# A change to a kernel

A Trainium2 kernel in raw Bass. Each change is traced through the code before it is run; then its result is given, and at the end why.

## The inputs

From the reference program:

~~~python
kernel_name = 'mk_vit_tower_d1_tok_img1024_r4_a1b711'
~~~

The reference program's inputs, by name, type and shape:

~~~text
x: float32 [16, 512, 256, 4]
L0_tok_weight: float32 [256, 4]
L0_tok_weighted_sum: float32 [256, 256]
L0_attn_wq: float32 [256, 1024]
L0_attn_wk: float32 [256, 1024]
L0_attn_wv: float32 [256, 1024]
L0_attn_wo: float32 [1024, 256]
L0_attn_proj: float32 [64, 64]
L0_attn_w1: float32 [256, 1024]
L0_attn_b1: float32 [1024]
L0_attn_w2: float32 [1024, 256]
L0_attn_b2: float32 [256]
L0_attn_g1: float32 [256]
L0_attn_beta1: float32 [256]
L0_attn_g2: float32 [256]
L0_attn_beta2: float32 [256]
L0_ffn_gate_w: float32 [9, 256]
L0_ffn_dyn_gate_w: float32 [8, 128, 256]
L0_ffn_dyn_up_w: float32 [8, 128, 256]
L0_ffn_dyn_down_w: float32 [8, 256, 128]
L0_ffn_sh_gate_w: float32 [1, 512, 256]
L0_ffn_sh_up_w: float32 [1, 512, 256]
L0_ffn_sh_down_w: float32 [1, 256, 512]
~~~

## The kernel

This version passes the check below. Parts that the changes do not touch are left out, as marked.

~~~python
import math
from contextlib import ExitStack
import concourse.bass as bass
from concourse import mybir
F32 = mybir.dt.float32
F16 = mybir.dt.float16
U32 = mybir.dt.uint32
ALU = mybir.AluOpType
ACT = mybir.ActivationFunctionType
AX = mybir.AxisListType
P = 128
T = 512
SEQS = 16
D = 256
DT = D // P
XK = 8
HEADS = 16
DH = 64
QT = HEADS * DH // P
VW = DH + 1
CH = 4
# ... lines 22 to 35 left out
TOK_SCALE = 256.0
V_SCALE = 64.0
WO_SCALE = 64.0
PHI_DOWN = 16.0
QK_SCALE = 1 / PHI_DOWN
def count(i, per, k):
    return i * per + k
def units(u, per, k):
    return count(u[0], 2 * per, u[1] * per + k)
def after(u, n):
# ... lines 46 to 48 left out
def exp_ln_tables(nc, act):
    act.add_instruction(mybir.InstLoadActFuncSet(name=nc.get_next_instruction_name(), act_func_set_id=EXP_LN_SET))
# ... lines 51 to 60 left out
def attention_phase(nc, io, w1_w, w2_w, mlp_loaded):
    with ExitStack() as ctx:
        def sb(name, shape, dt=F32):
            return ctx.enter_context(nc.sbuf_tensor(name, [P, *shape], dt))
        def sem(name):
            return ctx.enter_context(nc.semaphore(name))
# ... lines 67 to 77 left out
        with ExitStack() as pre:
            def tmp(name, shape, dt=F32):
                return pre.enter_context(nc.sbuf_tensor(name, [P, *shape], dt))
# ... lines 81 to 96 left out
            qk_hi = pre.enter_context(nc.semaphore("qk_hi"))
# ... lines 98 to 102 left out
            with nc.Block() as block:
# ... lines 104 to 136 left out
                def _(act):
                    act.dma_start(wqkT[:, 0:QT, :], io["wqT"].rearrange("(t p) n -> p t n", p=P)).then_inc(proj_loaded, 16)
                    act.dma_start(wqkT[:, QT:2 * QT, :], io["wkT"].rearrange("(t p) n -> p t n", p=P)).then_inc(proj_loaded, 16)
                    for k in range(XK):
# ... lines 141 to 143 left out
                        nc.scalar.activation(qk_h[:, k % DT, qk_cols(k)], ps[k % 2][:, :], ACT.Copy,
                                             scale=QK_SCALE).then_inc(qk_hi, 1)
# ... lines 146 to 197 left out
        def bank(name, dt=F32):
            return ctx.enter_context(nc.psum_tensor(name, [P, 2048 // (4 if dt == F32 else 2)], dt))
# ... lines 200 to 363 left out
        def _(sp):
# ... lines 365 to 370 left out
            def rows(name, u):
                return io[name][u[0], :, :, u[1] * HALF:(u[1] + 1) * HALF].rearrange("t p n -> p t n")
# ... lines 373 to 381 left out
            def clear_slots(e):
                rows = io["slot_dram"][e * SLOTS:(e + 1) * SLOTS, :].rearrange("(p n) w -> p n w", p=P)
# ... lines 384 to 422 left out
        def _(pe):
# ... lines 424 to 427 left out
            def half(u):
# ... lines 429 to 487 left out
            def scores(i, c, q):
# ... lines 489 to 493 left out
                for k, h in enumerate(quad_heads(q)):
                    rows = slice(DH * (h % 2), DH * (h % 2) + DH)
# ... lines 496 to 565 left out
        def _(act):
            exp_ln_tables(nc, act)
            def split(u, k):
                act.wait_ge(x_loaded[k], units(u, 16, 16))
                if some(units(u, XS, k + 1 - XS)):
                    act.wait_ge(tok_done, units(u, XS, k + 1 - XS))
                nc.scalar.activation(xh[:, k, :, :], xs[:, k, :, :], ACT.Copy).then_inc(xh_ready, 1)
            def h(u):
# ... lines 574 to 577 left out
                nc.scalar.activation(hT[:, :, :], pM[:, :].rearrange("p (m n) -> p m n", m=DT), ACT.Copy,
                                     scale=1 / TOK_SCALE).then_inc(h_ready, 1)
# ... lines 580 to 602 left out
            def features(w, n, bank_no, before):
# ... lines 604 to 607 left out
                nc.scalar.activation(rz[:, s, :, :], pF[bank_no][:, :].rearrange("p (b n) -> p b n", b=2), ACT.Relu,
                                     scale=-PHI_DOWN).then_inc(z_read, 1)
# ... lines 610 to 614 left out
            def values(w, n, bank_no, before):
                c, eight = 2 * w[1] + n // 2, n % 2
                act.wait_ge(v_done, units(w, VALS, n + 1))
                nc.scalar.activation(vh[:, c, 8 * eight:8 * eight + 8, 0:DH],
                                     pF[bank_no][:, :].rearrange("p (h e) -> p h e", e=DH), ACT.Copy,
                                     scale=1 / V_SCALE).then_inc(vh_ready, 1)
# ... lines 621 to 657 left out
        def _(ve):
# ... lines 659 to 748 left out
            def sums(i, c, g):
# ... lines 750 to 753 left out
                if c == 0:
# ... lines 755 to 759 left out
                    for b in range(2):
                        rows = slice(b * DH, (b + 1) * DH)
                        nc.vector.tensor_copy(kvacc[rows, pairs, b, :], found[rows, :, b, :]).then_inc(kva_ready, 1)
                else:
# ... lines 764 to 766 left out
                    for b in range(2):
                        rows = slice(b * DH, (b + 1) * DH)
# ... lines 769 to 773 left out
        def _(gp):
# ... lines 775 to 777 left out
            def split(u, k):
                gp.wait_ge(xh_ready, units(u, XS, k + 1))
                if some(units(u, XS, k + 1 - XS)):
                    gp.wait_ge(tok_done, units(u, XS, k + 1 - XS))
                nc.gpsimd.tensor_tensor(xl[:, k, :, :], xs[:, k, :, :], xh[:, k, :, :], ALU.subtract).then_inc(xl_ready, 1)
# ... lines 783 to 788 left out
            def scores_split(i, c, q):
                if q % 2 == 0:
                    gp.wait_ge(sh_ready, count(i, 16, 4 * c + q + 1))
                    nc.gpsimd.tensor_tensor(sl[:, q, :, :], sm[:, 0, :, :], sh[:, q, :, :],
                                            ALU.subtract).then_inc(sl_ready[0], 1)
            def outputs_split(i, c, g):
                n = 4 * c + g
                gp.wait_ge(oh_ready, count(i, 16, n + 1))
                nc.gpsimd.tensor_tensor(ol[:, n % 2, :], on[:, n % 2, :, :].rearrange("p a b -> p (a b)"),
                                        oh[:, n % 2, :], ALU.subtract).then_inc(ol_ready, 1)
            def sums_split(i, c, g):
# ... lines 800 to 802 left out
                nc.gpsimd.tensor_tensor(kvl[:, pairs, :, :], kvacc[:, pairs, :, :], kvh[:, pairs, :, :],
                                        ALU.subtract).then_inc(kvl_ready, 1)
            run(gp, dict(split=split, phi=phi, scores_split=scores_split, outputs_split=outputs_split,
                         sums_split=sums_split))
FT = 8
EXPERTS = 8
SLOTS = 1280
TILES = SLOTS // P
TOP = 4
ST = 4
TOKENS = SEQS * T
DUMMIES = P
W1_SCALE = 64.0
W2_SCALE = 64.0
# ... lines 817 to 828 stand in the diff
        def sem(name):
            return ctx.enter_context(nc.semaphore(name))
        w1_h, w1_l = sb("w1_h", [DT, FT * P], F16), sb("w1_l", [DT, FT * P], F16)
        w2_h, w2_l = sb("w2_h", [FT, D], F16), sb("w2_l", [FT, D], F16)
        sg_h, sg_l = sb("sg_h", [DT, 2 * ST * P], F16), sb("sg_l", [DT, 2 * ST * P], F16)
        sd_h, sd_l = sb("sd_h", [ST, D], F16), sb("sd_l", [ST, D], F16)
        gw_h, gw_l = sb("gw_h", [DT, EXPERTS + 1], F16), sb("gw_l", [DT, EXPERTS + 1], F16)
# ... lines 836 to 846 left out
        carry = sb("carry", [EXPERTS])
# ... lines 848 to 856 left out
        with ExitStack() as pre:
            def tmp(name, shape, dt=F32):
                return pre.enter_context(nc.sbuf_tensor(name, [P, *shape], dt))
# ... lines 860 to 924 left out
        gz = sb("gz", [4, T])
        gh, gl = sb("gh", [FT, T], F16), sb("gl", [FT, T], F16)
# ... lines 927 to 940 left out
        rw, m0, rank = sb("rw", [CH, EXPERTS]), sb("m0", [CH, EXPERTS]), sb("rank", [CH, EXPERTS])
        m16 = sb("m16", [CH, EXPERTS], F16)
# ... lines 943 to 945 left out
        def bank(name):
            return ctx.enter_context(nc.psum_tensor(name, [P, 512], F32))
        pW = [bank("pW0"), bank("pW1")]
# ... lines 949 to 954 stand in the diff
             "var2_done", "rs2_step", "tn2_ready", "n2h_ready", "n2l_ready")]
        (w1_done, gz_ready, gh_ready, gl_even, gl_odd, hx_added, w2_done, ht_ready, st3_ready, mv3_ready,
         rs3_step, xn_ready, xnh_ready, xnl_ready) = [sem(n) for n in (
             "w1_done", "gz_ready", "gh_ready", "gl_even", "gl_odd", "hx_added", "w2_done", "ht_ready", "st3_ready",
             "mv3_ready", "rs3_step", "xn_ready", "xnh_ready", "xnl_ready")]
        (lg_done, lg_ready, xt_done, xf_ready, gu_done, sz_ready, az_ready, ah_ready,
         al_ready, down_done, ob_ready, ob_stored) = [sem(n) for n in (
             "lg_done", "lg_ready", "xt_done", "xf_ready", "gu_done", "sz_ready",
             "az_ready", "ah_ready", "al_ready", "down_done", "ob_ready", "ob_stored")]
        (route, route_exp, mask_ready, cum_done, cum_read, routed, rows_sent, pads_zeroed) = [sem(n) for n in (
            "route", "route_exp", "mask_ready", "cum_done", "cum_read", "routed", "rows_sent", "pads_zeroed")]
        passed = sem("passed2")
        def run(engine, s):
            def body(i, before, after):
# ... lines 969 to 986 left out
                if before:
                    s["gate_up"](i - 1, after, (0,))
                if after:
                    s["shift2"](i + 1)
                if before:
                    s["gate_up"](i - 1, after, (1,))
                s["norm3"](i)
# ... lines 994 to 1010 stand in the diff
            s["scale2"](0)
            s["shift2"](0)
# ... lines 1013 to 1015 left out
                body(i, True, True)
            body(SEQS - 2, True, True)
# ... lines 1018 to 1023 stand in the diff
            return type(i) is int and i == 0
        block = ctx.enter_context(nc.Block())
        @block.sync
        def _(sp):
# ... lines 1028 to 1031 left out
            def store_out(i):
                rows = io["out"][0:TOKENS, :].rearrange("(s c p) n -> s p c n", c=CH, p=P)
                sp.wait_ge(ob_ready, count(i, CH, CH))
                sp.dma_start(rows[i], ob[:, :, :]).then_inc(ob_stored, 16)
            load(1)
            load(2)
            load(3)
            store_out(0)
            for i in range(2, SEQS - 2):
# ... lines 1041 to 1046 stand in the diff
        @block.tensor
        def _(pe):
            def three(out, wh, wl, mh, ml, first, last):
                pe.matmul(out, wh, mh, start=first, stop=False, skip_group_check=True)
                pe.matmul(out, wl, mh, start=False, stop=False, skip_group_check=True)
                return pe.matmul(out, wh, ml, start=False, stop=last, skip_group_check=True)
# ... lines 1053 to 1065 stand in the diff
                mm.then_inc(var2_done, 1)
            def w1(i, before, js):
                if js[0] == 0:
                    pe.wait_ge(n2h_ready, count(i, DT, DT))
                    pe.wait_ge(n2l_ready, count(i, DT, DT))
                for j in js:
                    if j >= 2:
                        pe.wait_ge(gz_ready, count(i, FT, j - 1))
                    elif not (type(i) is int and i < 2):
                        pe.wait_ge(az_ready, count(i, ST, -ST))
# ... lines 1076 to 1080 left out
            def w2(i, js):
# ... lines 1082 to 1094 left out
                for j in js:
                    pe.wait_ge(gh_ready, count(i, FT, j + 1))
                    pe.wait_ge(gl_odd if j % 2 else gl_even, count(i, FT // 2, j // 2 + 1))
# ... lines 1098 to 1101 left out
                if js[-1] == FT - 1:
                    mm.then_inc(w2_done, 1)
            def gate_up(i, after, js):
                if js[0] == 0:
                    pe.wait_ge(xf_ready, count(i, 2, 2))
                for j in js:
                    g, u = (pW[0], pW[1]) if j % 2 == 0 else (pA[0], pA[1])
                    if j >= 2:
                        pe.wait_ge(az_ready, count(i, ST, j - 1))
                    elif j == 0 and after is not None:
                        pe.wait_ge(gz_ready, count(i + 1, FT, FT))
                    elif j == 0:
                        pe.wait_ge(gz_ready, FT * SEQS)
                    elif after:
# ... lines 1116 to 1122 stand in the diff
                            mm = three(out[:, :], sg_h[:, t, cols], sg_l[:, t, cols], xnh[:, t, :], xnl[:, t, :],
                                       t == 0, t == DT - 1)
                        mm.then_inc(gu_done, 1)
            def down(i, ks):
                pe.wait_ge(ht_ready, 2 * SEQS if i == SEQS - 1 else count(i + 1, 2, 2))
                for k in ks:
                    pe.wait_ge(ah_ready, count(i, ST, k + 1))
                    pe.wait_ge(al_ready, count(i, ST, k + 1))
                    for c in range(CH):
                        toks = slice(c * P, (c + 1) * P)
                        mm = three(pY[c % 2][:, c // 2 * D:(c // 2 + 1) * D], ah[:, k, toks], al[:, k, toks],
                                   sd_h[:, k, :], sd_l[:, k, :], k == 0 and c < 2, k == ST - 1)
                if ks[-1] == ST - 1:
                    mm.then_inc(down_done, 1)
            def logits(i):
# ... lines 1138 to 1143 stand in the diff
                    for t in range(DT):
# ... lines 1145 to 1159 stand in the diff
                            w = (part * DT + t) * 2 + c
                            words = slice((part * DT + t) * P // 2, (part * DT + t + 1) * P // 2)
                            mm = pe.transpose(bank16[:, w * P:(w + 1) * P],
                                              xt[:, i % XT, 2 * half + c, words].bitcast(F16), ident16[:, :])
# ... lines 1164 to 1173 stand in the diff
                        first = False
                    if c < CH:
                        mm = pe.matmul(out, upto16[:, :], m16[:, c, :], start=first, stop=True, skip_group_check=True)
                        first = False
                mm.then_inc(cum_done, 1)
            def nothing(i, *rest):
                pass
# ... lines 1181 to 1190 stand in the diff
                for m in range(DT):
# ... lines 1192 to 1204 stand in the diff
                    act.wait_ge(tn2_ready, count(i, DT, 0))
                nc.scalar.activation(rs2[:, :], ln2[:, :], ACT.Exp, scale=-0.5).then_inc(rs2_step, 1)
            def shift2(i):
                for m in range(DT):
                    act.wait_ge(tn2_ready, count(i, DT, m + 1))
                    if not at_start(i):
                        act.wait_ge(w1_done, count(i, FT, 0))
                    nc.scalar.activation(n2h[:, m, :], tn2[:, m, :], ACT.Identity,
                                         bias=vecs[:, 1, m:m + 1]).then_inc(n2h_ready, 1)
            def w1(i, before, js):
                for j in js:
                    act.wait_ge(w1_done, count(i, FT, j + 1))
                    if j >= 4 or not at_start(i):
# ... lines 1218 to 1223 stand in the diff
                    act.wait_ge(ob_ready, count(i, CH, -CH))
                for b in range(2):
# ... lines 1226 to 1231 stand in the diff
                if i > 0:
                    act.wait_ge(xn_ready, count(i, CH, 0))
                nc.scalar.activation(rs3[:, :], ln3[:, :], ACT.Exp, scale=-0.5).then_inc(rs3_step, 1)
            def norm3(i):
# ... lines 1236 to 1238 left out
                for half in range(2):
                    act.wait_ge(xn_ready, count(i, CH, 2 * half + 2))
                    nc.scalar.activation(xt[:, i % XT, 2 * half:2 * half + 2, 0:D // 2].bitcast(F16),
                                         xn[:, 2 * half:2 * half + 2, :], ACT.Copy).then_inc(xnh_ready, 1)
            def gate_up(i, after, js):
                for j in js:
                    g = pW[0] if j % 2 == 0 else pA[0]
                    act.wait_ge(gu_done, count(i, 2 * ST, 2 * j + 1))
                    if j >= 2 or not at_start(i):
                        act.wait_ge(az_ready, count(i, ST, j - 1))
                    nc.scalar.activation(sz[:, j % 2, :], g[:, :], ACT.Silu, scale=1 / SH_SCALE).then_inc(sz_ready, 1)
            def logits(i):
                act.wait_ge(lg_done, count(i, 1, 1))
                if not at_start(i):
# ... lines 1253 to 1278 stand in the diff
            def centre2(i):
                ve.wait_ge(mean2_done, count(i, 1, 1))
                if not at_start(i):
                    ve.wait_ge(tn2_ready, count(i, DT, 0))
                for m in range(DT):
                    nc.vector.tensor_tensor(xc2[:, m, :], x1[:, m, :], pA[0][:, :], ALU.subtract).then_inc(xc2_ready, 1)
            def scale2(i):
                ve.wait_ge(rs2_step, count(i, 2, 2))
                ve.wait_ge(xc2_ready, count(i, DT, DT))
# ... lines 1288 to 1290 left out
                for m in range(DT):
                    nc.vector.scalar_tensor_tensor(tn2[:, m, :], xc2[:, m, :], vecs[:, 0, m:m + 1], rs2[:, :],
                                                   ALU.mult, ALU.mult).then_inc(tn2_ready, 1)
            def shift2(i):
                for m in range(DT):
                    ve.wait_ge(tn2_ready, count(i, DT, m + 1))
                    ve.wait_ge(n2h_ready, count(i, DT, m + 1))
                    nc.vector.scalar_tensor_tensor(n2l[:, m, :], tn2[:, m, :], vecs[:, 1, m:m + 1], n2h[:, m, :],
                                                   ALU.add, ALU.subtract).then_inc(n2l_ready, 1)
            def w1(i, before, js):
# ... lines 1301 to 1313 stand in the diff
                    ve.wait_ge(xn_ready, count(i, CH, 0))
                for b in range(2):
                    ve.wait_ge(ht_ready, count(i, 2, b + 1))
# ... lines 1317 to 1321 left out
            def norm3(i):
# ... lines 1323 to 1327 left out
                for c in range(CH):
                    nc.vector.tensor_scalar(xn[:, c, :], ht[:, i % 2, c, :], mv3[:, c, 0:1], rs3[:, c:c + 1],
                                            ALU.subtract, ALU.mult).then_inc(xn_ready, 1)
            def gate_up(i, after, js):
                for j in js:
                    u = pW[1] if j % 2 == 0 else pA[1]
                    ve.wait_ge(gu_done, count(i, 2 * ST, 2 * j + 2))
                    ve.wait_ge(sz_ready, count(i, ST, j + 1))
                    if j >= 2 or not at_start(i):
                        ve.wait_ge(al_ready, count(i, ST, j - 1))
                    nc.vector.scalar_tensor_tensor(az[:, j % 2, :], u[:, :], 1 / SH_SCALE, sz[:, j % 2, :],
                                                   ALU.mult, ALU.mult).then_inc(az_ready, 1)
                    ve.wait_ge(az_ready, count(i, ST, j + 1))
# ... lines 1341 to 1348 stand in the diff
                ve.wait_ge(routed, count(i, 1, 1))
                ve.wait_ge(ht_ready, count(i, 2, 2))
                if not at_start(i):
                    ve.wait_ge(ob_stored, count(i, 16, 0))
                ve.wait_ge(down_done, count(i, 1, 1))
                for c in range(CH):
                    nc.vector.scalar_tensor_tensor(ob[:, c, :], pY[c % 2][:, c // 2 * D:(c // 2 + 1) * D], w8[:, c:c + 1],
                                                   ht[:, i % 2, c, :],
                                                   ALU.mult, ALU.add).then_inc(ob_ready, 1)
            def flat(t):
                return t[:, :, :].rearrange("p c e -> p (c e)")
            def routing(i, lo, hi):
                E = EXPERTS
                state = [0]
                def link(make):
                    state[0] += 1
                    if lo < state[0] <= hi:
                        make().then_inc(route, 1)
                        ve.wait_ge(route, count(i, ROUTE_STEPS, state[0]))
# ... lines 1368 to 1380 left out
                lead, ex, cprev, su, mu, mf, t1, t2, gd = few
# ... lines 1382 to 1408 left out
                link(lambda: V.scalar_tensor_tensor(t2[:, :, :], rank[:, :, :], TOP - 0.5, t2[:, :, :],
                                                    ALU.is_lt, ALU.mult))
                link(lambda: V.tensor_tensor(rw[:, :, :], mu[:, :, :], t2[:, :, :], ALU.mult))
                link(lambda: V.tensor_reduce(s1[:, :], rw[:, :, :], AX.X, ALU.add))
                link(lambda: V.reciprocal(r1_[:, :], s1[:, :]))
                link(lambda: V.tensor_tensor(rw[:, :, :], rw[:, :, :], per_chunk(r1_), ALU.mult))
                link(lambda: V.tensor_scalar(m0[:, :, :], rw[:, :, :], 0.0, None, ALU.is_gt))
                assert state[0] == MASK_AFTER
# ... lines 1417 to 1425 stand in the diff
                    ve.wait_ge(cum_read, count(i, 1, 1))
                link(lambda: V.tensor_scalar(t2[:, :, :], mf[:, :, :], 1.0, 1e30, ALU.subtract, ALU.mult))
                link(lambda: V.tensor_tensor(ml9[:, :, 0:E], lg[:, :, 0:E], mf[:, :, :], ALU.mult))
                link(lambda: V.tensor_tensor(ml9[:, :, 0:E], ml9[:, :, 0:E], t2[:, :, :], ALU.add))
                link(lambda: V.tensor_copy(ml9[:, :, E], lg[:, :, E]))
                link(lambda: V.tensor_reduce(mx[:, :], ml9[:, :, :], AX.X, ALU.max))
                link(lambda: V.tensor_tensor(ml9[:, :, :], ml9[:, :, :], mx[:, :].unsqueeze(2).broadcast_to([P, CH, E + 1]),
# ... lines 1433 to 1459 left out
                if hi == ROUTE_STEPS:
                    if i >= 1:
                        ve.wait_ge(rows_sent, count(i, 16 * CH * TOP, 0))
                    V.scalar_tensor_tensor(slot_u[:, :, :], slot_f[:, :, :], -1.0, far[:, :, :],
                                           ALU.add, ALU.add).then_inc(routed, 1)
                assert state[0] == ROUTE_STEPS, state
            def logits(i):
# ... lines 1467 to 1480 stand in the diff
                gp.wait_ge(x0_in, count(i, 16, 16))
                gp.wait_ge(at_in, count(i, 16, 16))
                if not at_start(i):
                    gp.wait_ge(xc2_ready, count(i, DT, 0))
                    gp.wait_ge(mean2_done, count(i, 1, 0))
                    gp.wait_ge(hx_ready, count(i, DT, 0))
                for m in range(DT):
                    nc.gpsimd.tensor_tensor(x1[:, m, :], x0b[:, m, :], atb[:, m, :], ALU.add).then_inc(x1_ready, 1)
            def w1(i, before, js):
                for j in (j for j in js if j % 2 == 0):
                    gp.wait_ge(gh_ready, count(i, FT, j + 1))
                    nc.gpsimd.tensor_tensor(gl[:, j, :], gz[:, j % 4, :], gh[:, j, :], ALU.subtract).then_inc(gl_even, 1)
                    if before and not (type(i) is int and i < 2):
                        send(i - 2, *((1, (2,)), (1, (3,)), (2, (0,)), (2, (1,)))[j // 2])
            def sums(i):
# ... lines 1496 to 1499 left out
                for m in range(DT):
                    nc.gpsimd.tensor_tensor(hx[:, m, :], hb[:, m, :], x1[:, m, :], ALU.add).then_inc(hx_ready, 1)
            def gate_up(i, after, js):
# ... lines 1503 to 1507 left out
            def low3(i, half):
                gp.wait_ge(xnh_ready, count(i, 2, half + 1))
                if half == 0 and i >= XT:
                    gp.wait_ge(rows_sent, count(i - XT + 1, 16 * CH * TOP, 0))
                    gp.wait_ge(xt_done, count(i - XT, 2, 2))
                rows_ = xt[:, i % XT, 2 * half:2 * half + 2, :]
                nc.gpsimd.tensor_tensor(rows_[:, :, D // 2:D].bitcast(F16), xn[:, 2 * half:2 * half + 2, :],
                                        rows_[:, :, 0:D // 2].bitcast(F16), ALU.subtract).then_inc(xnl_ready, 1)
            def rows_ahead(i):
# ... lines 1517 to 1531 left out
            def nothing(i, *rest):
# ... lines 1533 to 1536 left out
            def counts(i):
                pass
            def down(i, ks):
# ... lines 1540 to 1551 left out
            def w2(i, js):
                if js[0] > 0 and not (type(i) is int and i < 2):
                    send(i - 2, 2, (2, 3))
                    send(i - 2, 3, range(TOP))
            def mean2(i):
                if type(i) is int and i < 2:
# ... lines 1558 to 1577 stand in the diff
        def sem(name):
            return ctx.enter_context(nc.semaphore(name))
# ... lines 1580 to 1587 stand in the diff
        ah, al = sb("ah3", [2, 2 * P], F16), sb("al3", [2, 2 * P], F16)
        yb = sb("yb", [4, D])
        pT = [bank("pT3a"), bank("pT3b")]
# ... lines 1591 to 1598 stand in the diff
        d_done, y_ready = sem("d_done"), sem("y_ready")
        added = [sem(f"added{n}") for n in range(4)]
        passed = sem("passed")
        ALL = EXPERTS * GROUPS
        def landed(engine, n):
            engine.wait_ge(added[n % 4], 16 * (n // 4 + 1))
        block = ctx.enter_context(nc.Block())
        @block.sync
        def _(sp):
            def rows(g):
                e, part = g // GROUPS, g % GROUPS
                if g >= RING:
                    landed(sp, 2 * (g - RING))
                    landed(sp, 2 * (g - RING) + 1)
                table = io["slot_dram"][e * SLOTS:(e + 1) * SLOTS, :].rearrange("(p n) w -> p n w", p=P)
                sp.dma_start(xg[:, g % RING, :, :], table[:, 2 * part:2 * part + 2, :]).then_inc(rows_in[g % RING], 16)
            def weights(e):
# ... lines 1616 to 1630 stand in the diff
            def three(out, wh_, wl_, mh, ml, first, last):
                pe.matmul(out, wh_, mh, start=first, stop=False, skip_group_check=True)
                pe.matmul(out, wl_, mh, start=False, stop=False, skip_group_check=True)
                return pe.matmul(out, wh_, ml, start=False, stop=last, skip_group_check=True)
            def turn(g):
                pe.wait_ge(rows_in[g % RING], 16 * (g // RING + 1))
                if g >= 2:
                    pe.wait_ge(xf_ready, g - 1)
# ... lines 1639 to 1645 left out
            def gate_up(g):
                e = g // GROUPS
                if g % GROUPS == 0:
                    pe.wait_ge(wh_ready, e + 1)
                    pe.wait_ge(wl_ready, e + 1)
                pe.wait_ge(xf_ready, g + 1)
                if g >= 2:
                    pe.wait_ge(az_ready, g - 1)
# ... lines 1654 to 1659 left out
            def down(g):
# ... lines 1661 to 1681 left out
        def _(act):
            def split(e):
                act.wait_ge(w_in[e % 2], 16 * (e // 2 + 1))
                if e >= 2:
                    act.wait_ge(d_done, (e - 1) * GROUPS)
                nc.scalar.activation(wh[:, e % 2, :], wf[:, e % 2, :], ACT.Copy, scale=DYN_SCALE).then_inc(wh_ready, 1)
            def silu(g):
                act.wait_ge(gu_done, g + 1)
                if g >= 2:
                    act.wait_ge(az_ready, g - 1)
                nc.scalar.activation(sz[:, g % 2, :], pG[g % 2][:, 0:2 * P], ACT.Silu,
                                     scale=1 / DYN_SCALE).then_inc(sz_ready, 1)
            def weigh(g):
                act.wait_ge(d_done, g + 1)
                for b in range(2):
                    n, w = 2 * g + b, ROW_W + g // GROUPS
                    if n >= 4:
# ... lines 1699 to 1705 stand in the diff
                silu(g)
                if g > 0:
# ... lines 1708 to 1710 left out
        def _(ve):
            def split(e):
                ve.wait_ge(wh_ready, e + 1)
                nc.vector.scalar_tensor_tensor(wl[:, e % 2, :], wf[:, e % 2, :], DYN_SCALE, wh[:, e % 2, :],
                                               ALU.mult, ALU.subtract).then_inc(wl_ready, 1)
            def features(g):
# ... lines 1717 to 1719 left out
                nc.vector.tensor_copy(xf[:, g % 2, :, :], pT[g % 2][:, :].bitcast(F16).rearrange(
                    "p (w n) -> p w n", n=2 * P)).then_inc(xf_ready, 1)
            def hidden(g):
                s = g % 2
                ve.wait_ge(sz_ready, g + 1)
                nc.vector.scalar_tensor_tensor(az[:, s, :], pG[s][:, 2 * P:], 1 / DYN_SCALE, sz[:, s, :],
                                               ALU.mult, ALU.mult).then_inc(az_ready, 1)
                ve.wait_ge(az_ready, g + 1)
                if g >= 2:
                    ve.wait_ge(d_done, g - 1)
# ... lines 1730 to 1736 stand in the diff
                    features(g + 1)
                if g % GROUPS == 1 and g // GROUPS + 1 < EXPERTS:
                    split(g // GROUPS + 1)
                hidden(g)
        @block.gpsimd
        def _(gp):
            identity(nc, gp, ident[:, :], made, 0)
            for n in range(2 * ALL):
# ... lines 1745 to 1748 left out
                gp.sem_inc(passed, 1)
                nc.gpsimd.indirect_dma_start(io["out"], bass.IndirectOffsetOnAxis(xg[:, n // 2 % RING, n % 2, ROW_ID:ROW_ID + 1], 0),
# ... lines 1751 to 1756 stand in the diff
        w1_w = ctx.enter_context(nc.sbuf_tensor("w1_w", [P, DT, FT * P], F32))
# ... lines 1758 to 1765 stand in the diff
    from concourse.bass_utils import run_bass_kernel_spmd
    def plain(a):
# ... lines 1768 to 1800 left out
    io, launch = {}, {}
    for name, v in arrays.items():
        launch[f"in_{name}"] = v
        io[name] = nc.dram_tensor(f"in_{name}", list(v.shape), mybir.dt.from_np(v.dtype), kind="ExternalInput").ap()
    io["out"] = nc.dram_tensor("out_rows", [TOKENS + DUMMIES, D], F32, kind="ExternalOutput").ap()
    for name in ("h_dram", "x0_dram", "at_dram"):
        io[name] = nc.dram_tensor(name, [SEQS, DT, P, T], F32, kind="Internal").ap()
    io["xrow_dram"] = nc.dram_tensor("xrow_dram", [TOKENS + DUMMIES, 2 * D], F16, kind="Internal").ap()
    io["list_dram"] = nc.dram_tensor("list_dram", [EXPERTS * SLOTS, 2], U32, kind="Internal").ap()
# ... lines 1810 to 1812 left out
~~~

## The check

Each version is built for the chip and then run in the instruction-level simulator with its race detector on. The run must end, and the outputs must be finite and agree with the reference within bounds. A version can fail by a data race, a semaphore race, a deadlock, NaN or inf, wrong values, a read of memory that it has not written, or a refusal by the build. The simulator fills memory that was never written with NaN and refuses most reads of bytes that still belong to an earlier tile.

## Change 1, to the kernel above

~~~diff
--- before.py
+++ after.py
@@ -817,12 +817,15 @@
 GATE_SCALE = 8.0
 SH_SCALE = 16.0
 SHD_SCALE = 16.0
+DYN_SCALE = 8.0
+WCOLS = 2 * DT * P + D
 FAR = 1.0e6
 ROW_ID = D
 ROW_W = D + 1
 ROW = 272
 XT = 3
-def mlp_phase(nc, io, w1_w, w2_w, mlp_loaded):
+COUNTS = 64
+def mlp_phase(nc, io, w1_w, w2_w, mlp_loaded, ew):
     with ExitStack() as ctx:
         def sb(name, shape, dt=F32):
             return ctx.enter_context(nc.sbuf_tensor(name, [P, *shape], dt))
@@ -949,6 +952,7 @@
         pY = [bank("pY0"), bank("pY1")]
         pA = [bank("pA0"), bank("pA1")]
         pL = bank("pL")
+        pX = bank("pX")
         (x1_ready, hb_ready, hx_ready, mean2_done, xc2_ready, sq2_ready, var2_done, rs2_step,
          tn2_ready, n2h_ready, n2l_ready) = [sem(n) for n in (
              "x1_ready", "hb_ready", "hx_ready", "mean2_done", "xc2_ready", "sq2_ready",
@@ -994,17 +998,21 @@
                 if before:
                     s["gate_up"](i - 1, after, (2,))
                 s["low3"](i, 0)
+                s["low3"](i, 1)
                 if before:
                     s["gate_up"](i - 1, after, (3,))
-                s["low3"](i, 1)
+                    s["rest"](i - 1)
                 s["rows_ahead"](i)
+                s["turn_rows"](i, 0)
                 if before:
+                    s["exp2"](i - 1)
                     s["down"](i - 1, (0, 1))
-                s["turn_rows"](i, before, 0)
+                s["turn_rows"](i, 1)
                 if before:
-                    s["down"](i - 1, (2, 3))
-                s["turn_rows"](i, before, 1)
+                    s["down"](i - 1, (2,))
                 s["logits"](i)
+                if before:
+                    s["down"](i - 1, (3,))
             s["mean2"](0)
             s["centre2"](0)
             s["var2"](0)
@@ -1018,6 +1026,8 @@
             body(SEQS - 1, True, False)
             s["mask"](SEQS - 1)
             s["counts"](SEQS - 1)
+            s["exp2"](SEQS - 1)
+            s["rest"](SEQS - 1)
             s["gate_up"](SEQS - 1, None, range(ST))
             s["down"](SEQS - 1, range(ST))
         def at_start(i):
@@ -1041,6 +1051,8 @@
                 load(i + 2)
                 store_out(i - 1)
             store_out(SEQS - 3)
+            for e in range(2):
+                sp.dma_start(ew.wf[:, e, :], io["dyn_w"][e]).then_inc(ew.w_in[e], 16)
             store_out(SEQS - 2)
             store_out(SEQS - 1)
             sp.wait_ge(ob_stored, 16 * SEQS)
@@ -1053,13 +1065,13 @@
             def mean2(i):
                 pe.wait_ge(x1_ready, count(i, DT, DT))
                 if not (type(i) is int and i < 2):
-                    pe.wait_ge(xf_ready, count(i, 2, -2))
+                    pe.wait_ge(az_ready, count(i, ST, -ST))
                 for t in range(DT):
                     mm = pe.matmul(pA[0][:, :], ones[:, :], x1[:, t, :], start=(t == 0), stop=(t == DT - 1))
                 mm.then_inc(mean2_done, 1)
             def var2(i):
                 if not (type(i) is int and i < 2):
-                    pe.wait_ge(cum_read, count(i, 1, -1))
+                    pe.wait_ge(az_ready, count(i, ST, -ST))
                 pe.wait_ge(sq2_ready, count(i, DT, DT))
                 for t in range(DT):
                     mm = pe.matmul(pA[1][:, :], ones[:, :], sq2[:, t, :], start=(t == 0), stop=(t == DT - 1))
@@ -1116,7 +1128,7 @@
                         pe.wait_ge(xc2_ready, count(i + 2, DT, DT))
                         pe.wait_ge(rs2_step, count(i + 2, 2, 1))
                     else:
-                        pe.wait_ge(cum_read, count(i, 1, 1))
+                        pe.wait_ge(az_ready, count(i, ST, 0))
                     for out, base in ((g, 0), (u, ST * P)):
                         cols = slice(base + j * P, base + (j + 1) * P)
                         for t in range(DT):
@@ -1138,6 +1150,7 @@
                 pe.wait_ge(xf_ready, count(i, 2, 2))
                 if i > 0:
                     pe.wait_ge(lg_ready, count(i, 1, 0))
+                    pe.wait_ge(cum_read, count(i, 1, 0))
                 n = EXPERTS + 1
                 for c in range(CH):
                     toks = slice(c * P, (c + 1) * P)
@@ -1145,15 +1158,12 @@
                         mm = three(pL[:, c * n:(c + 1) * n], xnh[:, t, toks], xnl[:, t, toks], gw_h[:, t, :],
                                    gw_l[:, t, :], c == 0 and t == 0, t == DT - 1)
                 mm.then_inc(lg_done, 1)
-            def turn_rows(i, before, half):
+            def turn_rows(i, half):
                 pe.wait_ge(xnh_ready, count(i, 2, half + 1))
                 pe.wait_ge(xnl_ready, count(i, 2, half + 1))
-                if before:
-                    pe.wait_ge(az_ready, count(i, ST, 0))
-                else:
-                    pe.wait_ge(xc2_ready, count(i + 1, DT, DT))
-                    pe.wait_ge(rs2_step, count(i + 1, 2, 1))
-                bank16 = pA[half][:, :].bitcast(F16)
+                if i > 0 or half > 0:
+                    pe.wait_ge(xf_ready, count(i, 2, half))
+                bank16 = pX[:, :].bitcast(F16)
                 for part in range(2):
                     for t in range(DT):
                         for c in range(2):
@@ -1164,10 +1174,10 @@
                 mm.then_inc(xt_done, 1)
             def counts(i):
                 pe.wait_ge(mask_ready, count(i, 1, 1))
-                pe.wait_ge(xf_ready, count(i, 2, 2))
+                pe.wait_ge(lg_ready, count(i, 1, 1))
                 first = True
                 for c in range(CH + 1):
-                    out = pA[1][:, c * EXPERTS:(c + 1) * EXPERTS]
+                    out = pL[:, COUNTS + c * EXPERTS:COUNTS + (c + 1) * EXPERTS]
                     for before in range(c):
                         mm = pe.matmul(out, ones16[:, :], m16[:, before, :], start=first, stop=before == CH - 1,
                                        skip_group_check=True)
@@ -1181,10 +1191,13 @@
             run(pe, dict(mean2=mean2, var2=var2, w1=w1, w2=w2, gate_up=gate_up, down=down,
                          centre2=nothing, scale2=nothing, shift2=nothing, mask=nothing, sums3=nothing,
                          rstd3=nothing, norm3=nothing, low3=nothing, rows_ahead=nothing, logits=logits,
-                         turn_rows=turn_rows, counts=counts))
+                         rest=nothing, exp2=nothing, turn_rows=turn_rows, counts=counts))
         @block.scalar
         def _(act):
             def mean2(i):
+                if at_start(i):
+                    residual(0)
+            def residual(i):
                 act.wait_ge(h_in, count(i, 16, 16))
                 if not at_start(i):
                     act.wait_ge(hx_ready, count(i, DT, 0))
@@ -1192,13 +1205,12 @@
                     nc.scalar.activation(hb[:, m, :], hb_in[:, m, :], ACT.Identity,
                                          bias=vecs[:, 2, m:m + 1]).then_inc(hb_ready, 1)
             def centre2(i):
+                exp_ln_tables(nc, act)
                 for m in range(DT):
                     act.wait_ge(xc2_ready, count(i, DT, m + 1))
                     nc.scalar.activation(sq2[:, m, :], xc2[:, m, :], ACT.Square).then_inc(sq2_ready, 1)
             def var2(i):
                 act.wait_ge(var2_done, count(i, 1, 1))
-                if type(i) is int and i < 2:
-                    exp_ln_tables(nc, act)
                 nc.scalar.activation(ln2[:, :], pA[1][:, :], ACT.Ln, bias=EPS).then_inc(rs2_step, 1)
                 act.wait_ge(rs2_step, count(i, 2, 1))
                 if not at_start(i):
@@ -1218,6 +1230,10 @@
                         act.wait_ge(gl_odd if j % 2 else gl_even, count(i, FT // 2, j // 2 - 1))
                     nc.scalar.activation(gz[:, j % 4, :], pW[j % 2][:, :], ACT.Gelu, scale=1 / W1_SCALE,
                                          bias=b1m[:, j:j + 1]).then_inc(gz_ready, 1)
+                    act.wait_ge(gz_ready, count(i, FT, j + 1))
+                    if j == 0 and not at_start(i):
+                        act.wait_ge(w2_done, count(i, 1, 0))
+                    nc.scalar.activation(gh[:, j, :], gz[:, j % 4, :], ACT.Copy).then_inc(gh_ready, 1)
             def sums3(i):
                 act.wait_ge(w2_done, count(i, 1, 1))
                 if i >= 2:
@@ -1226,6 +1242,8 @@
                     nc.scalar.activation(ht[:, i % 2, b:CH:2, :], pY[b][:, :].rearrange("p (c n) -> p c n", c=2), ACT.Copy,
                                          scale=1 / W2_SCALE).then_inc(ht_ready, 1)
             def rstd3(i):
+                if i == SEQS - 1:
+                    exp_ln_tables(nc, act)
                 act.wait_ge(mv3_ready, count(i, CH, CH))
                 nc.scalar.activation(ln3[:, :], mv3[:, :, 1], ACT.Ln, bias=EPS).then_inc(rs3_step, 1)
                 act.wait_ge(rs3_step, count(i, 2, 1))
@@ -1253,26 +1271,33 @@
                     act.wait_ge(routed, count(i, 1, 0))
                 nc.scalar.activation(lg[:, :, :], pL[:, 0:CH * (EXPERTS + 1)].rearrange("p (c e) -> p c e", c=CH),
                                      ACT.Copy, scale=1 / GATE_SCALE).then_inc(lg_ready, 1)
-                exp_ln_tables(nc, act)
+                if i == 0:
+                    exp_ln_tables(nc, act)
                 act.wait_ge(route, count(i, ROUTE_STEPS, EXP1_AFTER))
                 nc.scalar.activation(few[1][:, :, :], few[0][:, :, :], ACT.Exp).then_inc(route_exp, 1)
-            def turn_rows(i, before, half):
+            def low3(i, half):
+                if half == 0 and i < SEQS - 1:
+                    residual(i + 1)
+            def turn_rows(i, half):
                 act.wait_ge(xt_done, count(i, 2, half + 1))
                 if i > 0:
                     act.wait_ge(gu_done, count(i, 2 * ST, 0))
                     act.wait_ge(lg_done, count(i, 1, 0))
                 nc.scalar.activation(xf[:, :, :, half * 2 * P:(half + 1) * 2 * P].rearrange("p a t n -> p (a t) n"),
-                                     pA[half][:, :].bitcast(F16).rearrange("p (w n) -> p w n", n=2 * P),
+                                     pX[:, :].bitcast(F16).rearrange("p (w n) -> p w n", n=2 * P),
                                      ACT.Copy).then_inc(xf_ready, 1)
-            def counts(i):
+            def exp2(i):
                 exp_ln_tables(nc, act)
                 act.wait_ge(route, count(i, ROUTE_STEPS, EXP2_AFTER))
                 nc.scalar.activation(e9[:, :, :], ml9[:, :, :], ACT.Exp).then_inc(route_exp, 1)
             def nothing(i, *rest):
                 pass
             run(act, dict(mean2=mean2, centre2=centre2, var2=var2, scale2=nothing, shift2=shift2, mask=nothing, w1=w1,
-                          w2=nothing, sums3=sums3, rstd3=rstd3, norm3=norm3, low3=nothing, rows_ahead=nothing,
-                          gate_up=gate_up, down=nothing, logits=logits, turn_rows=turn_rows, counts=counts))
+                          w2=nothing, sums3=sums3, rstd3=rstd3, norm3=norm3, low3=low3, rows_ahead=nothing,
+                          gate_up=gate_up, down=nothing, logits=logits, turn_rows=turn_rows, counts=nothing,
+                          rest=nothing, exp2=exp2))
+            act.wait_ge(ew.w_in[0], 16)
+            nc.scalar.activation(ew.wh[:, 0, :], ew.wf[:, 0, :], ACT.Copy, scale=DYN_SCALE).then_inc(ew.wh_ready, 1)
         @block.vector
         def _(ve):
             ve.memset(xt[:, :, :, ROW_W + EXPERTS:ROW], 0).then_inc(pads_zeroed, 1)
@@ -1301,13 +1326,11 @@
                 if js[0] == 0 and not at_start(i):
                     ve.wait_ge(w2_done, count(i, 1, 0))
                 for j in js:
-                    ve.wait_ge(gz_ready, count(i, FT, j + 1))
-                    nc.vector.tensor_copy(gh[:, j, :], gz[:, j % 4, :]).then_inc(gh_ready, 1)
                     if j % 2 == 1:
                         ve.wait_ge(gh_ready, count(i, FT, j + 1))
                         nc.vector.tensor_tensor(gl[:, j, :], gz[:, j % 4, :], gh[:, j, :], ALU.subtract).then_inc(gl_odd, 1)
                     if before:
-                        routing(i - 1, EXP1_AFTER + 2 * j, EXP1_AFTER + 2 * j + 2)
+                        routing(i - 1, EXP1_AFTER + 3 * j, EXP1_AFTER + 3 * j + 3)
             def sums3(i):
                 if i > 0:
                     ve.wait_ge(rs3_step, count(i, 2, 0))
@@ -1341,8 +1364,6 @@
                     if not at_start(i):
                         ve.wait_ge(down_done, count(i, 1, 0))
                     nc.vector.tensor_copy(ah[:, j, :], az[:, j % 2, :]).then_inc(ah_ready, 1)
-                    if after is not None and j < ST - 1:
-                        routing(i, ROUTE_CUTS[j], ROUTE_CUTS[j + 1])
             def down(i, ks):
                 if ks[-1] < ST - 1:
                     return
@@ -1417,9 +1438,9 @@
                 if lo < MASK_AFTER <= hi:
                     V.tensor_copy(m16[:, :, :], m0[:, :, :]).then_inc(mask_ready, 1)
                 wait(cum_done, 1, 1)
-                link(lambda: V.tensor_tensor(t1[:, :, :], pA[1][:, 0:CH * E].rearrange("p (c e) -> p c e", c=CH),
+                link(lambda: V.tensor_tensor(t1[:, :, :], pL[:, COUNTS:COUNTS + CH * E].rearrange("p (c e) -> p c e", c=CH),
                                              carry[:, :].unsqueeze(1).broadcast_to([P, CH, E]), ALU.add))
-                link(lambda: V.tensor_tensor(carry[:, :], carry[:, :], pA[1][:, CH * E:(CH + 1) * E], ALU.add))
+                link(lambda: V.tensor_tensor(carry[:, :], carry[:, :], pL[:, COUNTS + CH * E:COUNTS + (CH + 1) * E], ALU.add))
                 if lo < state[0] <= hi:
                     V.scalar_tensor_tensor(mf[:, :, :], t1[:, :, :], SLOTS + 0.5, m0[:, :, :],
                                            ALU.is_lt, ALU.mult).then_inc(cum_read, 1)
@@ -1467,14 +1488,20 @@
                 ve.wait_ge(lg_ready, count(i, 1, 1))
                 routing(i, 0, EXP1_AFTER)
             def mask(i):
-                routing(i, EXP1_AFTER + (0 if type(i) is int and i == SEQS - 1 else 2 * FT), MASK_AFTER)
+                routing(i, EXP1_AFTER + (0 if i == SEQS - 1 else 3 * FT), MASK_AFTER)
             def counts(i):
-                routing(i, MASK_AFTER, ROUTE_STEPS if type(i) is int and i == SEQS - 1 else ROUTE_CUTS[0])
+                routing(i, MASK_AFTER, COUNTED_AFTER)
+            def rest(i):
+                routing(i, COUNTED_AFTER, ROUTE_STEPS)
             def nothing(i, *rest):
                 pass
             run(ve, dict(mean2=nothing, centre2=centre2, var2=nothing, scale2=scale2, shift2=shift2, mask=mask, w1=w1,
                          w2=nothing, sums3=sums3, rstd3=nothing, norm3=norm3, low3=nothing, rows_ahead=nothing,
-                         gate_up=gate_up, down=down, logits=logits, turn_rows=nothing, counts=counts))
+                         gate_up=gate_up, down=down, logits=logits, turn_rows=nothing, counts=counts,
+                         rest=rest, exp2=nothing))
+            ve.wait_ge(ew.wh_ready, 1)
+            nc.vector.scalar_tensor_tensor(ew.wl[:, 0, :], ew.wf[:, 0, :], DYN_SCALE, ew.wh[:, 0, :],
+                                           ALU.mult, ALU.subtract).then_inc(ew.wl_ready, 1)
         @block.gpsimd
         def _(gp):
             def rows(i):
@@ -1558,20 +1585,19 @@
                     rows(i)
             run(gp, dict(mean2=mean2, centre2=nothing, var2=var2, scale2=nothing, shift2=nothing, mask=nothing, w1=w1,
                          w2=w2, sums3=nothing, rstd3=nothing, norm3=nothing, low3=low3, rows_ahead=rows_ahead,
-                         gate_up=gate_up, down=down, logits=nothing, turn_rows=nothing, counts=counts))
+                         gate_up=gate_up, down=down, logits=nothing, turn_rows=nothing, counts=counts,
+                         rest=nothing, exp2=nothing))
             gp.wait_ge(rows_sent, 16 * CH * TOP * SEQS)
 ROUTE_STEPS = 51
 EXP1_AFTER = 2
 MASK_AFTER = 28
+COUNTED_AFTER = 30
 EXP2_AFTER = 36
-ROUTE_CUTS = (43, 46, 49, ROUTE_STEPS)
-DYN_SCALE = 8.0
-WCOLS = 2 * DT * P + D
 GROUPS = TILES // 2
 PG = 2 * GROUPS
 PT = 2 * TILES
-RING = 6
-def routed_phase(nc, io):
+RING = 12
+def routed_phase(nc, io, ew):
     with ExitStack() as ctx:
         def sb(name, shape, dt=F32):
             return ctx.enter_context(nc.sbuf_tensor(name, [P, *shape], dt))
@@ -1580,8 +1606,8 @@
         def bank(name):
             return ctx.enter_context(nc.psum_tensor(name, [P, 512], F32))
         ident = sb("ident3", [P], F16)
-        wf = sb("wf", [2, WCOLS])
-        wh, wl = sb("wh", [2, WCOLS], F16), sb("wl", [2, WCOLS], F16)
+        wf, wh, wl = ew.wf, ew.wh, ew.wl
+        w_in, wh_ready, wl_ready = ew.w_in, ew.wh_ready, ew.wl_ready
         xg = sb("xg", [RING, 2, ROW], U32)
         xf = sb("xf", [2, 2 * DT, 2 * P], F16)
         sz, az = sb("sz3", [2, 2 * P]), sb("az3", [2, 2 * P])
@@ -1591,8 +1617,6 @@
         pG = [bank("pG3a"), bank("pG3b")]
         pD = [bank("pD3a"), bank("pD3b")]
         made = sem("made3")
-        w_in = [sem("w_in0"), sem("w_in1")]
-        wh_ready, wl_ready = sem("wh_ready"), sem("wl_ready")
         rows_in = [sem(f"rows_in{n}") for n in range(RING)]
         t_done, xf_ready, gu_done = sem("t_done"), sem("xf_ready"), sem("gu_done3")
         sz_ready, az_ready, ah_ready, al_ready = sem("sz_ready3"), sem("az_ready3"), sem("ah_ready3"), sem("al_ready3")
@@ -1616,15 +1640,11 @@
                 if e >= 2:
                     sp.wait_ge(wl_ready, e - 1)
                 sp.dma_start(wf[:, e % 2, :], io["dyn_w"][e]).then_inc(w_in[e % 2], 16)
-            rows(0)
-            weights(0)
-            rows(1)
-            weights(1)
-            for g in range(2, RING):
+            for g in range(RING):
                 rows(g)
             for g in range(RING, ALL):
-                if g % GROUPS == 2 and g // GROUPS + 1 < EXPERTS:
-                    weights(g // GROUPS + 1)
+                if g % GROUPS == RING % GROUPS:
+                    weights(g // GROUPS)
                 rows(g)
         @block.tensor
         def _(pe):
@@ -1699,7 +1719,6 @@
                         landed(act, n - 4)
                     nc.scalar.activation(yb[:, n % 4, :], pD[g % 2][:, b * D:(b + 1) * D], ACT.Copy,
                                          scale=xg[:, g % RING, b, w:w + 1].bitcast(F32)).then_inc(y_ready, 1)
-            split(0)
             for g in range(ALL):
                 if g % GROUPS == 1 and g // GROUPS + 1 < EXPERTS:
                     split(g // GROUPS + 1)
@@ -1730,7 +1749,6 @@
                 nc.vector.tensor_copy(ah[:, s, :], az[:, s, :]).then_inc(ah_ready, 1)
                 ve.wait_ge(ah_ready, g + 1)
                 nc.vector.tensor_tensor(al[:, s, :], az[:, s, :], ah[:, s, :], ALU.subtract).then_inc(al_ready, 1)
-            split(0)
             features(0)
             for g in range(ALL):
                 if g + 1 < ALL:
@@ -1751,6 +1769,14 @@
                                              yb[:, n % 4, :], None, compute_op=ALU.add).then_inc(added[n % 4], 16)
             for n in range(2 * ALL - 4, 2 * ALL):
                 landed(gp, n)
+class ExpertWeights:
+    def __init__(self, nc, ctx):
+        self.wf = ctx.enter_context(nc.sbuf_tensor("wf", [P, 2, WCOLS], F32))
+        self.wh = ctx.enter_context(nc.sbuf_tensor("wh", [P, 2, WCOLS], F16))
+        self.wl = ctx.enter_context(nc.sbuf_tensor("wl", [P, 2, WCOLS], F16))
+        self.w_in = [ctx.enter_context(nc.semaphore(f"w_in{e}")) for e in range(2)]
+        self.wh_ready = ctx.enter_context(nc.semaphore("wh_ready"))
+        self.wl_ready = ctx.enter_context(nc.semaphore("wl_ready"))
 def build(nc, io):
     io["slot_dram"] = nc.dram_tensor("slot_dram", [EXPERTS * SLOTS, ROW], U32, kind="Internal").ap()
     with ExitStack() as ctx:
@@ -1758,8 +1784,9 @@
         w2_w = ctx.enter_context(nc.sbuf_tensor("w2_w", [P, FT, D], F32))
         mlp_loaded = ctx.enter_context(nc.semaphore("mlp_loaded"))
         attention_phase(nc, io, w1_w, w2_w, mlp_loaded)
-        mlp_phase(nc, io, w1_w, w2_w, mlp_loaded)
-    routed_phase(nc, io)
+        ew = ExpertWeights(nc, ctx)
+        mlp_phase(nc, io, w1_w, w2_w, mlp_loaded, ew)
+        routed_phase(nc, io, ew)
 def kernel(**inputs):
     import numpy as np
     import concourse.bacc as bacc
~~~

### Trace

1. The diff, hunk by hunk.
 - Constants move; `COUNTS = 64`; `mlp_phase` takes `ew`.
 - A bank `pX` is added beside pW, pY, pA and pL.
 - `body` reorders low3, adds `rest` and `exp2`, splits `down` and moves `turn_rows`.
 - Tail: `exp2` and `rest` for item 15.
 - SP: two early loads of `ew.wf`.
 - PE `mean2` and `var2`: waits change to `az_ready, count(i, ST, -ST)`.
 - PE `gate_up`, last branch: `cum_read` becomes `az_ready, count(i, ST, 0)`.
 - PE `logits` gains a `cum_read` wait; `turn_rows` uses pX; `counts` writes pL columns from 64.
 - ACT: `residual` moves from mean2 to low3; table loads move; `gh` copies come from VE; `turn_rows` reads pX; `exp2` replaces `counts`.
 - VE: gh copies go, three routing links per j, counts read from pL, `rest` is added, early `wl` split.
 - Routed phase: `RING` becomes 12; weights come from `ew`; the first splits go.
 - `ExpertWeights` is allocated in `build`.

2. Banks. One F32 bank is 512 columns, 2 KiB. pW, pY and pA are two each, pL one, pX one: 8 of the 8 banks. The Trainium skill's PSUM page gives 8 banks per partition, so the count fits exactly.

3. pX as transpose target. Each half writes w = 0..7, each 128 f16 columns, so 1024 f16 columns: exactly 2 KiB. For half 1 of item i PE waits `xf_ready` ≥ 2i+1, so half 0 has been copied out; for half 0 of item i it waits 2i. PE write and ACT read of the bank are ordered.

4. pL shared by logits and counts. Logits use columns 0..35; counts use 64..103. Does the start flag of one group damage the other? `counts` waits `lg_ready` ≥ i+1, so the logits have been read. `logits(i)` waits `cum_read` ≥ i, so counts(i-1) have been read. The first matmul of each group clears the bank's bits only after the other group's last read. Closed by those two waits.

5. gh on ACT. `gz_ready` ≥ 8i+j+1 is awaited before the copy, so the same-engine read is ordered. Overwriting gh waits `w2_done` ≥ i. The VE gl for odd j still waits `gh_ready`; the gp gl for even j does too. The old VE `gz_ready` wait left with the copy, but gh_ready follows gz on ACT, so the gz read is covered.

6. exp2 and rest. VE `rest(i-1)` runs links 31..51 and needs ACT `exp2(i-1)`. ACT reaches it after gate_up(i-1,3), residual(i+1) and turn_rows(i,0). The last needs PE transposes, which need xnh and xnl; both come from norm3 and low3, placed before VE's `rest`. No cycle is visible there.

7. PE `mean2`. The line is `pe.wait_ge(az_ready, count(i, ST, -ST))`, skipped only for an int i below 2. `count` is `i * per + k`, so for i = 2 the wait is 2*4 - 4 = 4. For i = 3 it is 8; for i = 15 it is 56. Which event makes az_ready 4? The increment is in VE `gate_up`, one per j, four per item: `az[:, j % 2, :] ... .then_inc(az_ready, 1)`. The value 4 therefore means all of gate_up(0), j = 0..3.

8. When does gate_up(0) run relative to mean2(2)? `body` calls `s["gate_up"](i - 1, after, (0,))`, then `s["shift2"](i + 1)`, then gate_up for 1, 2 and 3. Thus gate_up(0) belongs to body(1), the same body that runs shift2(2). The call site of mean2 in the body is left out, so the order must come from waits.

9. PE gate_up(0, j = 1) in body(1), branch `elif after:`, waits `pe.wait_ge(xc2_ready, count(i + 2, DT, DT))`. With i = 0 and DT = 2 that is 2*2 + 2 = 6. The increments of xc2_ready are in VE `centre2`, two per item, so 6 means centre2(2) is complete. centre2(2) begins with `ve.wait_ge(mean2_done, count(i, 1, 1))`, which is 3, and the third increment is the last matmul of mean2(2).

10. The dependency by hand. mean2(2) on PE needs az_ready ≥ 4. That needs az for j = 1 of item 0, hence `gu_done` ≥ 2*1+2 = 4, hence PE's gate_up(0, 1). That needs xc2_ready ≥ 6, hence mean2_done ≥ 3, hence mean2(2). If PE issues mean2(2) first, it stops at az_ready with at most earlier values; if it issues gate_up(0,1) first, it stops at xc2_ready. Neither order escapes, so the left-out call site does not decide.

11. Could another increment raise az_ready earlier? The unchanged lines `pe.wait_ge(az_ready, count(i, ST, j - 1))` and ACT's `az_ready, count(i, ST, j - 1)` fit four per item exactly. Before body(1) no gate_up has run, since body's calls stand under `if before:` and item -1 does not exist. The count is 0 there. The removed wait, `xf_ready, count(i, 2, -2)`, was 2 for i = 2: both halves of item 0, finished in body(0), with no such loop. The same form in `w1` is harmless because w1(i) runs one body later: w1(2) needs gate_up(0) in body(1).

12. PE `var2(2)` now waits the same value 4 and its `rs2_step` result is the other half of gate_up(0,1)'s wait, `count(i + 2, 2, 1)` = 5. It closes a second loop of the same kind.

13. Remaining places. The `wf` loads go into memory allocated in `build` before both phases, and ACT waits `ew.w_in[0]` ≥ 16 before the split; VE waits `wh_ready` ≥ 1. In the ring, weights(e) for e = 2 is issued at g = 12, since GROUPS is 5 and 12 % 5 = 2 = RING % GROUPS, giving g // GROUPS = 2; the first two experts were loaded early. The sequence 2..7 is covered by g = 12, 17, ..., 37.

14. Weighing. The PSUM sharing and the weight handover close. The mean2 wait does not: by steps 9 and 10 PE is held in body(1) on every schedule, before the output of any item. Nothing earlier in the printed lines faults. The forecast is a deadlock.

Verdict before the run: it deadlocks (chance of passing: 4 in 100).

### Result

The version deadlocked.

~~~text
DeadlockException: Deadlock detected!
simulate(): machine quiescent with 51 timeline(s) still parked — deadlock:
  core 0 I-36800: parked on SemWait { wait: SyncWait { sync_type: semaphore, id: 179, ant_name: Some("hb_ready"), wait_mode: sem_ge_imm, wait_value: Some(6), wait_reg: None }, receive_overhead_ns: 0 }
  core 0 I-37151: parked on SemWait { wait: SyncWait { sync_type: semaphore, id: 209, ant_name: Some("az_ready"), wait_mode: sem_ge_imm, wait_value: Some(4), wait_reg: None }, receive_overhead_ns: 29 }
~~~

## Trying a fix

Step 10 found this cycle: the wait for az_ready at 4 is mean2(2)'s count(2, ST, -ST). The hb_ready wait at 6 likely follows from residual(2) being held. The pA waits must name the item one body older; step 12's var2 wait needs the same mend.

~~~diff
--- before.py
+++ after.py
@@ -1065,12 +1065,12 @@
             def mean2(i):
                 pe.wait_ge(x1_ready, count(i, DT, DT))
-                if not (type(i) is int and i < 2):
-                    pe.wait_ge(az_ready, count(i, ST, -ST))
+                if not (type(i) is int and i < 3):
+                    pe.wait_ge(az_ready, count(i, ST, -2 * ST))
                 for t in range(DT):
                     mm = pe.matmul(pA[0][:, :], ones[:, :], x1[:, t, :], start=(t == 0), stop=(t == DT - 1))
                 mm.then_inc(mean2_done, 1)
             def var2(i):
-                if not (type(i) is int and i < 2):
-                    pe.wait_ge(az_ready, count(i, ST, -ST))
+                if not (type(i) is int and i < 3):
+                    pe.wait_ge(az_ready, count(i, ST, -2 * ST))
                 pe.wait_ge(sq2_ready, count(i, DT, DT))
                 for t in range(DT):
~~~

For i = 3 both waits become 4, reached by gate_up(0) in body(1), so the cycle opens and the last gate_up reader of pA stays ordered. At i = 2 no gate_up has used pA; x1_ready and sq2_ready order the older readers of its banks. The risk is the left-out call order around residual, now in low3, and the sums that need hb_ready. It could hide a second cycle, but the printed waits fit together. Chance of passing: 82 in 100.

The patched version passed the check.

The run confirms that the cycle is gone and that nothing behind it fails in the simulator; the patched version was not run on a chip. The patch cures the fault and takes no wait below the last `gate_up` use of pA. It gives up no part of the change. The printed code shows no other place to mend, though no run tested the other hunks alone. The reading of `hb_ready` rested on left-out lines.

## Why change 1 failed

The rule, from the code and the message, is that a wait must not need work queued behind it on the same engine, or work that the guarded instruction itself must first make possible.

The kernel before the change waited `xf_ready` ≥ 2 in `mean2` and `cum_read` ≥ 1 in `var2` at i = 2, both made from item 0 without `gate_up(0)`. A chip would hang too, since these are real semaphore waits; not run.

The trace in hindsight. Steps 9 and 10 hold and decided it. Step 12's second loop through `var2(2)` is real too, and the patched version removes it with the same condition. Step 8 noted that the call site of `mean2` is left out, and step 10 showed that either order stalls, so nothing rested on it. The simulator's pass of the patched version answers, for the simulator and for the version as a whole, the doubts about pX, the shared pL, the gh copies and the weight handover in steps 3, 4, 5 and 13. The trace did not mention the `hb_ready` wait.

To carry over. When a change replaces the semaphore or the count of a wait in a software-pipelined body, work out which body makes the awaited count for the first item that waits. Then check whether that work itself waits for the guarded instruction, or stands behind the wait on the same engine.
